# First hand-synchronised version: top-2 mixture of experts with residual, then quaternion rotation, split over five engines

A Trainium2 kernel in raw Bass, reviewed for correctness before it was run.

## The reference

~~~python
import numpy as np
import jax
import jax.numpy as jnp
def _softmax(x, axis=-1):
    return jax.nn.softmax(x, axis=axis)
def _gelu(x):
    return jax.nn.gelu(x, approximate=True)
def _silu(x):
    return jax.nn.silu(x)
def _sigmoid(x):
    return jax.nn.sigmoid(x)
def _layernorm(x, axis=-1, eps=1e-05):
    m = jnp.mean(x, axis=axis, keepdims=True)
    v = jnp.var(x, axis=axis, keepdims=True)
    return (x - m) / jnp.sqrt(v + eps)
def _scatter_add(tgt, idx, src, axis=0):
    return tgt.at[idx].add(src)
def _segment_sum(src, seg, n):
    return jax.ops.segment_sum(src, seg, n)
kernel_name = 'mk_cond_resid_d2_seqx_r8_23d0c1'
def setup_inputs(seed: int=0):
    np.random.seed(seed)
    _w = jnp.asarray
    def _rec_inputs():
        import jax
        import jax.numpy as jnp
        _rk = jax.random.key(seed)
        x = -0.0002928 + 1 * jax.random.normal(jax.random.fold_in(_rk, 1), (2, 512, 128), jnp.float32)
        _lenS = 512 - jax.random.randint(jax.random.fold_in(_rk, 7), (2,), 0, max(1, 512 // 4) + 1, jnp.int32)
        _lenS2 = 512 - jax.random.randint(jax.random.fold_in(_rk, 8), (2,), 0, max(1, 512 // 4) + 1, jnp.int32)
        cond_256 = -0.106481 + 1.03144 * jax.random.normal(jax.random.fold_in(_rk, 11), (2, 32), jnp.float32)
        return (x, cond_256)
    x, cond_256 = _rec_inputs()
    def _L0_cond_setup():
        import jax, jax.numpy as jnp
        import numpy as np
        TOP_K = 2
        EPS = 1e-06
        B, S, H, G, E, M = (2, 256, 128, 32, 8, 256)
        key = jax.random.key(seed)
        ks = jax.random.split(key, 16)
        s_h = 1.0 / np.sqrt(H)
        s_g = 1.0 / np.sqrt(G)
        s_m = 1.0 / np.sqrt(M)
        return {'x': jax.random.normal(ks[0], (B, S, H), jnp.float32), 'genre_embed': jax.random.normal(ks[1], (B, 1, G), jnp.float32), 'rms_w': jnp.ones((H,), jnp.float32), 'wg_W': jax.random.normal(ks[2], (H, E), jnp.float32) * s_h, 'wg_b': jnp.zeros((E,), jnp.float32), 'gg_W': jax.random.normal(ks[3], (G, E), jnp.float32) * s_g, 'gg_b': jnp.zeros((E,), jnp.float32), 'W1': jax.random.normal(ks[4], (E, H, M), jnp.float32) * s_h, 'b1': jnp.zeros((E, M), jnp.float32), 'W2': jax.random.normal(ks[5], (E, M, M), jnp.float32) * s_m, 'b2': jnp.zeros((E, M), jnp.float32), 'W3': jax.random.normal(ks[6], (E, M, H), jnp.float32) * s_m, 'b3': jnp.zeros((E, H), jnp.float32)}
    _L0_cond_all = _L0_cond_setup()
    _L0_cond_in = {k: v for k, v in _L0_cond_all.items() if k in ('rms_w', 'wg_W', 'wg_b', 'gg_W', 'gg_b', 'W1', 'b1', 'W2', 'b2', 'W3', 'b3')}
    del _L0_cond_all
    def _L1_cond_setup():
        import jax, jax.numpy as jnp
        import numpy as np
        EPS = 1e-08
        def hamilton(q1, q2):
            w1, x1, y1, z1 = (q1[..., i, :] for i in range(4))
            w2, x2, y2, z2 = (q2[..., i, :] for i in range(4))
            w = w1 * w2 - x1 * x2 - y1 * y2 - z1 * z2
            x = w1 * x2 + x1 * w2 + y1 * z2 - z1 * y2
            y = w1 * y2 - x1 * z2 + y1 * w2 + z1 * x2
            z = w1 * z2 + x1 * y2 - y1 * x2 + z1 * w2
            return jnp.stack([w, x, y, z], axis=-2)
        def _normalize(q):
            return q / jnp.sqrt(jnp.sum(q * q, axis=0, keepdims=True) + EPS)
        key = jax.random.key(seed)
        k1, k2, k3, k4 = jax.random.split(key, 4)
        B, T, d_model = (4, 512, 128)
        quat_dim = d_model // 4
        x = jax.random.normal(k1, (B, T, d_model), dtype=jnp.float32)
        q_left = jax.random.normal(k2, (4, quat_dim), dtype=jnp.float32)
        q_right = jax.random.normal(k3, (4, quat_dim), dtype=jnp.float32)
        spectral_gate = jax.random.uniform(k4, (1, 1, 1, quat_dim), dtype=jnp.float32)
        return {'x': x, 'q_left': q_left, 'q_right': q_right, 'spectral_gate': spectral_gate}
    _L1_cond_all = _L1_cond_setup()
    _L1_cond_in = {k: v for k, v in _L1_cond_all.items() if k in ('q_right', 'spectral_gate')}
    del _L1_cond_all
    return {'x': x, 'cond_256': cond_256, 'L0_cond_rms_w': _L0_cond_in['rms_w'], 'L0_cond_wg_W': _L0_cond_in['wg_W'], 'L0_cond_wg_b': _L0_cond_in['wg_b'], 'L0_cond_gg_W': _L0_cond_in['gg_W'], 'L0_cond_gg_b': _L0_cond_in['gg_b'], 'L0_cond_W1': _L0_cond_in['W1'], 'L0_cond_b1': _L0_cond_in['b1'], 'L0_cond_W2': _L0_cond_in['W2'], 'L0_cond_b2': _L0_cond_in['b2'], 'L0_cond_W3': _L0_cond_in['W3'], 'L0_cond_b3': _L0_cond_in['b3'], 'L1_cond_q_right': _L1_cond_in['q_right'], 'L1_cond_spectral_gate': _L1_cond_in['spectral_gate']}
def reference(x, cond_256, L0_cond_rms_w, L0_cond_wg_W, L0_cond_wg_b, L0_cond_gg_W, L0_cond_gg_b, L0_cond_W1, L0_cond_b1, L0_cond_W2, L0_cond_b2, L0_cond_W3, L0_cond_b3, L1_cond_q_right, L1_cond_spectral_gate):
    import jax
    import jax.numpy as jnp
    def _L0_cond_ref(x, genre_embed, rms_w, wg_W, wg_b, gg_W, gg_b, W1, b1, W2, b2, W3, b3):
        import jax, jax.numpy as jnp
        import numpy as np
        TOP_K = 2
        EPS = 1e-06
        E = W1.shape[0]
        var = jnp.mean(x * x, axis=-1, keepdims=True)
        xn = rms_w * (x * jax.lax.rsqrt(var + EPS))
        gate = xn @ wg_W + wg_b + (genre_embed @ gg_W + gg_b)
        gate_w = jax.nn.softmax(gate, axis=-1)
        topk_w, topk_i = jax.lax.top_k(gate_w, TOP_K)
        cw = jnp.sum(jax.nn.one_hot(topk_i, E, dtype=x.dtype) * topk_w[..., None], axis=-2)
        h1 = jax.nn.relu(jnp.einsum('bsh,ehm->bsem', x, W1) + b1)
        h2 = jax.nn.relu(jnp.einsum('bsem,emn->bsen', h1, W2) + b2)
        out_e = jnp.einsum('bsen,enh->bseh', h2, W3) + b3
        return jnp.einsum('bseh,bse->bsh', out_e, cw)
    def _L1_cond_ref(x, q_left, q_right, spectral_gate):
        import jax, jax.numpy as jnp
        import numpy as np
        EPS = 1e-08
        def hamilton(q1, q2):
            w1, x1, y1, z1 = (q1[..., i, :] for i in range(4))
            w2, x2, y2, z2 = (q2[..., i, :] for i in range(4))
            w = w1 * w2 - x1 * x2 - y1 * y2 - z1 * z2
            x = w1 * x2 + x1 * w2 + y1 * z2 - z1 * y2
            y = w1 * y2 - x1 * z2 + y1 * w2 + z1 * x2
            z = w1 * z2 + x1 * y2 - y1 * x2 + z1 * w2
            return jnp.stack([w, x, y, z], axis=-2)
        def _normalize(q):
            return q / jnp.sqrt(jnp.sum(q * q, axis=0, keepdims=True) + EPS)
        B, T, d_model = x.shape
        quat_dim = d_model // 4
        x_quat = x.reshape(B, T, 4, quat_dim)
        x_spectral = jnp.fft.fft(x_quat, axis=1)
        x_filtered = jnp.fft.ifft(x_spectral * spectral_gate, axis=1).real.astype(x.dtype)
        q_left_n = _normalize(q_left)
        q_right_n = _normalize(q_right)
        conj_sign = jnp.array([1.0, -1.0, -1.0, -1.0], dtype=x.dtype)[:, None]
        q_right_conj = q_right_n * conj_sign
        x_right = hamilton(x_filtered, q_right_conj)
        x_rotated = hamilton(q_left_n, x_right)
        return x_rotated.reshape(B, T, d_model)
    x = x + _L0_cond_ref(x, cond_256[:, None, :], L0_cond_rms_w, L0_cond_wg_W, L0_cond_wg_b, L0_cond_gg_W, L0_cond_gg_b, L0_cond_W1, L0_cond_b1, L0_cond_W2, L0_cond_b2, L0_cond_W3, L0_cond_b3)
    x = x + _L1_cond_ref(x, cond_256, L1_cond_q_right, L1_cond_spectral_gate)
    return x
_drawn_inputs = setup_inputs
def setup_inputs(seed=0):
    import zlib
    import numpy as np
    out = dict(_drawn_inputs(seed))
    spreads = {'L0_cond_rms_w': (1.0, 0.2),
     'L0_cond_wg_b': (0.0, 0.1),
     'L0_cond_gg_b': (0.0, 0.1),
     'L0_cond_b1': (0.0, 0.346),
     'L0_cond_b2': (0.0, 0.1),
     'L0_cond_b3': (0.0, 0.1)}
    factors = {}
    for name, (base, spread) in spreads.items():
        noise = np.random.default_rng([zlib.crc32(name.encode()), seed]).standard_normal(out[name].shape)
        drawn = base * np.exp(spread * noise) if base else spread * noise
        out[name] = jnp.asarray(drawn.astype(out[name].dtype))
    for name, factor in factors.items():
        out[name] = (out[name] * factor).astype(out[name].dtype)
    return out
~~~

## The kernel

A first version; none has passed the check yet.

The kernel computes the gated eight-expert MLP and its residual with activations kept transposed. It then folds the constant spectral gate, both quaternion products and the second residual into one 128×128 matrix `mix`, applied by a final matmul. Expert matmuls use float32r with a high/low split (three products) for near-fp32 accuracy. Weights, biases and routing rows are double-buffered, and layers 1, 2 and 3 of successive (expert, batch) units are pipelined across PE, ACT and DVE. Output leaves in half-batches so that copy and store overlap the last matmuls.

~~~python
from contextlib import ExitStack
import numpy as np
import concourse.bass as bass
from concourse import mybir
F32 = mybir.dt.float32
F32R = mybir.dt.float32r
ACT = mybir.ActivationFunctionType
ALU = mybir.AluOpType
AX = mybir.AxisListType
P = 128
B, S, H = 2, 512, 128
E, M, G = 8, 256, 32
MC = M // P
TB = S // P
T = B * TB
QC = 4
QD = H // QC
UNITS = E * B
RMS_EPS = 1e-6
NORM_EPS = 1e-8
BELOW_ALL = -3.0e38
W1_AT = 0
W2_AT = [M, 2 * M]
W3_AT = [3 * M, 3 * M + H]
W_COLS = 3 * M + MC * H
W_HALF = W_COLS // 2
SMALL = {}
_at = 0
for _name, _width in (("rms_w", 1), ("wg_W", E), ("q_right", QC), ("q_left", 2), ("gate", 1), ("rank", E),
                      ("right_sign", QC), ("left_sign", QC * QC), ("channel", QD), ("ident", P)):
    SMALL[_name] = (_at, _at + _width)
    _at += _width
SMALL_COLS = _at
def moe_rotate(nc, x_t, small, gate_rows, weights, biases, b3, out):
    cw_dram = nc.dram_tensor("cw_dram", [E, T * P], F32, kind="Internal").ap()
    ctx = ExitStack()
    with ctx:
        def sb(name, shape, dt=F32):
            return ctx.enter_context(nc.sbuf_tensor(name, shape, dt))
        def pb(name):
            return ctx.enter_context(nc.psum_tensor(name, [P, 512], F32))
        def sem(name):
            return ctx.enter_context(nc.semaphore(name))
        xT = sb("xT", [P, B, S])
        x_hi = sb("x_hi", [P, B, S], F32R)
        x_lo = sb("x_lo", [P, B, S], F32R)
        x_sq = sb("x_sq", [P, B, S])
        sm = sb("sm", [P, SMALL_COLS])
        gr = sb("gr", [G + 2, B + E])
        b3_sb = sb("b3_sb", [E, H])
        w_raw = [sb(f"w_raw{i}", [P, W_COLS]) for i in range(2)]
        w_hi = [sb(f"w_hi{i}", [P, W_COLS], F32R) for i in range(2)]
        w_lo = [sb(f"w_lo{i}", [P, W_COLS], F32R) for i in range(2)]
        bias = [sb(f"bias{i}", [P, 2 * MC]) for i in range(2)]
        cw_all = [sb(f"cw_all{i}", [P, T * P]) for i in range(2)]
        h1 = sb("h1", [P, MC, S])
        h1_hi = [sb(f"h1_hi{b}", [P, MC, S], F32R) for b in range(B)]
        h1_lo = [sb(f"h1_lo{b}", [P, MC, S], F32R) for b in range(B)]
        z2 = sb("z2", [P, MC, S])
        h2_hi = [sb(f"h2_hi{b}", [P, MC, S], F32R) for b in range(B)]
        h2_lo = [sb(f"h2_lo{b}", [P, MC, S], F32R) for b in range(B)]
        x1T = sb("x1T", [P, B, S])
        out_sb = sb("out_sb", [P, B, S])
        ones = sb("ones", [P, 1])
        minus_half = sb("minus_half", [P, T])
        wg_s = sb("wg_s", [P, E])
        ms = sb("ms", [P, T])
        rinv = sb("rinv", [P, T])
        logit = sb("logit", [P, T, E])
        top = sb("top", [P, T])
        below = sb("below", [P, T, E])
        prob = sb("prob", [P, T, E])
        key = sb("key", [P, T, E])
        best = sb("best", [P, T])
        first = sb("first", [P, T, E])
        rest = sb("rest", [P, T, E])
        second = sb("second", [P, T, E])
        total = sb("total", [P, T])
        scale = sb("scale", [P, T])
        cw = sb("cw", [P, E, T])
        cw_rows = sb("cw_rows", [E * T, P])
        cw_e = sb("cw_e", [E, T * P])
        q_sq = sb("q_sq", [P, QC + 2])
        q_pair = sb("q_pair", [P, 3])
        q_sum = sb("q_sum", [P, 2])
        q_norm = sb("q_norm", [P, 2])
        q_scale = sb("q_scale", [P, 1])
        right = sb("right", [P, QC])
        turned = sb("turned", [P, QC, QC])
        turned2 = sb("turned2", [P, QC, 2])
        turned1 = sb("turned1", [P, QC])
        part_a = sb("part_a", [P, QC])
        part_b = sb("part_b", [P, QC])
        coef = sb("coef", [P, QC])
        rot = sb("rot", [P, QC, QD])
        mix = sb("mix", [P, P])
        ps1 = [pb(f"ps1_{c}") for c in range(MC)]
        ps2 = [pb(f"ps2_{m}") for m in range(MC)]
        acc = [pb(f"acc{b}") for b in range(B)]
        misc = [pb(f"misc{b}") for b in range(B)]
        gate_ps = misc[0][:, 0:T * E].rearrange("p (t e) -> p t e", e=E)
        ssq_ps = misc[0][:, T * E:T * E + T]
        gbias_ps = misc[0][:, 128:128 + B * E]
        cwT_ps = misc[1][0:E * T, 0:P]
        def small_at(name):
            a, z = SMALL[name]
            return sm[:, a:z]
        rank_bc = small_at("rank").unsqueeze(1).to_broadcast([P, T, E])
        ident = small_at("ident")
        x_in = [sem(f"x_in{b}") for b in range(B)]
        small_in = sem("small_in")
        gr_in = sem("gr_in")
        b3_in = sem("b3_in")
        raw_in = [sem(f"raw_in{i}") for i in range(2)]
        bias_in = [sem(f"bias_in{i}") for i in range(2)]
        cw_in = [sem(f"cw_in{i}") for i in range(2)]
        cw_out = sem("cw_out")
        cw_e_in = sem("cw_e_in")
        out_done = sem("out_done")
        x_sq_done = sem("x_sq_done")
        x_hi_done = sem("x_hi_done")
        x_lo_done = sem("x_lo_done")
        wg_ready = sem("wg_ready")
        gate_done = sem("gate_done")
        ms_done = sem("ms_done")
        rinv_done = sem("rinv_done")
        below_done = sem("below_done")
        prob_done = sem("prob_done")
        cw_done = sem("cw_done")
        cwT_done = sem("cwT_done")
        cw_rows_done = sem("cw_rows_done")
        w_hi_done = sem("w_hi_done")
        w_lo_done = sem("w_lo_done")
        l1_done = sem("l1_done")
        h1_act = sem("h1_act")
        h1_lo_done = sem("h1_lo_done")
        l2_done = sem("l2_done")
        z2_done = sem("z2_done")
        h2_hi_done = sem("h2_hi_done")
        h2_lo_done = sem("h2_lo_done")
        l3_done = sem("l3_done")
        mix_done = sem("mix_done")
        x1_done = sem("x1_done")
        fin_done = sem("fin_done")
        out_ready = sem("out_ready")
        dve_order = sem("dve_order")
        pool_order = sem("pool_order")
        block = ctx.enter_context(nc.Block())
        LOOPS = 3
        def unit(k, s):
            return 4 * k + s, 2 * k + s // 2, (s // 2) % 2, s % 2
        @block.sync
        def _(sp):
            sp.dma_start(sm[:, :], small).then_inc(small_in, 16)
            sp.dma_start(xT[:, 0, :], x_t[:, 0, :]).then_inc(x_in[0], 16)
            sp.dma_start(xT[:, 1, :], x_t[:, 1, :]).then_inc(x_in[1], 16)
            sp.dma_start(gr[:, :], gate_rows).then_inc(gr_in, 16)
            for e in range(2):
                sp.dma_start(bias[e][:, :], biases[e]).then_inc(bias_in[e], 16)
            sp.dma_start(w_raw[1][:, :], weights[1]).then_inc(raw_in[1], 16)
            sp.dma_start(b3_sb[:, :], b3).then_inc(b3_in, 16)
            sp.wait_ge(cw_rows_done, 1)
            sp.dma_start(cw_dram.rearrange("e (t p) -> (e t) p", p=P), cw_rows[:, :]).then_inc(cw_out, 16)
            sp.wait_ge(cw_out, 16)
            for e in range(2):
                sp.dma_start(cw_all[e][:, :], cw_dram[e:e + 1, :].to_broadcast([P, T * P])).then_inc(cw_in[e], 16)
            sp.dma_start(cw_e[:, :], cw_dram).then_inc(cw_e_in, 16)
            with sp.Fori(0, E // 2 - 1) as k:
                for i in range(2):
                    e = 2 * k + i
                    sp.wait_ge(w_lo_done, 2 * e + 2)
                    sp.dma_start(w_raw[i][:, :], weights[bass.ds(e + 2, 1), :, :].rearrange("a p c -> (a p) c")).then_inc(raw_in[i], 16)
                    sp.wait_ge(z2_done, 2 * MC * (e + 1))
                    sp.dma_start(cw_all[i][:, :], cw_dram[bass.ds(e + 2, 1), :].to_broadcast([P, T * P])).then_inc(cw_in[i], 16)
                    sp.dma_start(bias[i][:, :], biases[bass.ds(e + 2, 1), :, :].rearrange("a p c -> (a p) c")).then_inc(bias_in[i], 16)
            for b in range(B):
                rows = out[b].rearrange("(t p) h -> p t h", p=P)
                for h in range(2):
                    t = slice(h * TB // 2, (h + 1) * TB // 2)
                    sp.wait_ge(out_ready, 2 * b + h + 1)
                    sp.dma_start(rows[:, t, :], out_sb[:, b, :].rearrange("p (t h) -> p t h", h=H)[:, t, :]).then_inc(out_done, 16)
            sp.wait_ge(out_done, 16 * 2 * B)
        @block.gpsimd
        def _(pool):
            count = [0]
            def then(ins):
                ins.then_inc(pool_order, 1)
                count[0] += 1
                pool.wait_ge(pool_order, count[0])
            tt = nc.gpsimd.tensor_tensor
            nc.gpsimd.memset(ones[:, :], 1.0).then_inc(wg_ready, 1)
            then(nc.gpsimd.memset(minus_half[:, :], -0.5))
            pool.wait_ge(small_in, 16)
            nc.gpsimd.tensor_scalar(wg_s[:, :], small_at("wg_W"), small_at("rms_w"), 1.0, ALU.mult, ALU.mult).then_inc(wg_ready, 1)
            pool.wait_ge(ms_done, 1)
            tt(rinv[:, :], ms[:, :], minus_half[:, :], ALU.pow).then_inc(rinv_done, 1)
            qr, ql = small_at("q_right"), small_at("q_left")
            tt(q_sq[:, 0:QC], qr, qr, ALU.mult)
            then(tt(q_sq[:, QC:QC + 2], ql, ql, ALU.mult))
            then(tt(q_pair[:, :], q_sq[:, 0:QC + 2:2], q_sq[:, 1:QC + 2:2], ALU.add))
            tt(q_sum[:, 0:1], q_pair[:, 0:1], q_pair[:, 1:2], ALU.add)
            then(nc.gpsimd.tensor_copy(q_sum[:, 1:2], q_pair[:, 2:3]))
            then(nc.gpsimd.tensor_scalar(q_sum[:, :], q_sum[:, :], NORM_EPS, 1.0, ALU.add, ALU.mult))
            then(tt(q_norm[:, :], q_sum[:, :], minus_half[:, 0:2], ALU.pow))
            then(tt(q_scale[:, :], q_norm[:, 0:1], q_norm[:, 1:2], ALU.mult))
            then(tt(q_scale[:, :], q_scale[:, :], small_at("gate"), ALU.mult))
            then(tt(right[:, :], qr, small_at("right_sign"), ALU.mult))
            then(tt(turned[:, :, :], small_at("left_sign").rearrange("p (i k) -> p i k", k=QC),
                    right[:, :].unsqueeze(1).to_broadcast([P, QC, QC]), ALU.mult))
            then(tt(turned2[:, :, :], turned[:, :, 0:2], turned[:, :, 2:4], ALU.add))
            then(tt(turned1[:, :], turned2[:, :, 0], turned2[:, :, 1], ALU.add))
            nc.gpsimd.tensor_scalar(part_a[:, :], right[:, :], ql[:, 0:1], q_scale[:, 0:1], ALU.mult, ALU.mult)
            then(nc.gpsimd.tensor_scalar(part_b[:, :], turned1[:, :], ql[:, 1:2], q_scale[:, 0:1], ALU.mult, ALU.mult))
            then(tt(coef[:, :], part_a[:, :], part_b[:, :], ALU.add))
            then(tt(rot[:, :, :], small_at("channel").unsqueeze(1).to_broadcast([P, QC, QD]),
                    coef[:, :].unsqueeze(2).to_broadcast([P, QC, QD]), ALU.mult))
            tt(mix[:, :], rot[:, :, :].rearrange("p i d -> p (i d)"), ident, ALU.add).then_inc(mix_done, 1)
        @block.scalar
        def _(act):
            fn = nc.scalar.activation
            def split_hi(k, s, half):
                _, e, i, _ = unit(k, s)
                cols = slice(half * W_HALF, (half + 1) * W_HALF)
                act.wait_ge(raw_in[i], 16 * (k + s // 4 + 1))
                if s >= 4:
                    if half == 0:
                        act.wait_ge(l2_done, MC * B * (e - 1))
                    else:
                        act.wait_ge(l3_done, B * (e - 1))
                fn(w_hi[i][:, cols], w_raw[i][:, cols], ACT.Copy).then_inc(w_hi_done, 1)
            def layer1_out(k, s):
                u, e, i, b = unit(k, s)
                if s % 2 == 0:
                    act.wait_ge(bias_in[i], 16 * (k + s // 4 + 1))
                for c in range(MC):
                    act.wait_ge(l1_done, MC * u + c + 1)
                    if s >= 1:
                        act.wait_ge(h1_lo_done, MC * (u - 1) + c + 1)
                    fn(h1[:, c, :], ps1[c][:, :], ACT.Relu, bias=bias[i][:, c:c + 1]).then_inc(h1_act, 1)
                    if s >= 2:
                        act.wait_ge(l2_done, MC * (u - 1))
                    fn(h1_hi[b][:, c, :], ps1[c][:, :], ACT.Relu, bias=bias[i][:, c:c + 1]).then_inc(h1_act, 1)
            def layer2_out(k, s):
                u, e, i, b = unit(k, s)
                for m in range(MC):
                    act.wait_ge(z2_done, MC * u + m + 1)
                    if s >= 2:
                        act.wait_ge(l3_done, u - 1)
                    fn(h2_hi[b][:, m, :], z2[:, m, :], ACT.Relu).then_inc(h2_hi_done, 1)
            def step(k, s):
                if not (isinstance(k, int) and 4 * k + s + 1 >= UNITS):
                    layer1_out(k, s + 1)
                if not (isinstance(k, int) and 4 * k + s + 2 >= UNITS):
                    split_hi(k, (s // 2 + 1) * 2, s % 2)
                layer2_out(k, s)
            act.dma_start(w_raw[0][:, :], weights[0]).then_inc(raw_in[0], 16)
            for b in range(B):
                act.wait_ge(x_in[b], 16)
                fn(x_sq[:, b, :], xT[:, b, :], ACT.Square).then_inc(x_sq_done, 1)
                if b == 0:
                    fn(x_hi[:, b, :], xT[:, b, :], ACT.Copy).then_inc(x_hi_done, 1)
                    split_hi(0, 0, 0)
            fn(x_hi[:, 1, :], xT[:, 1, :], ACT.Copy).then_inc(x_hi_done, 1)
            split_hi(0, 0, 1)
            layer1_out(0, 0)
            act.wait_ge(below_done, 1)
            fn(prob[:, :, :], below[:, :, :], ACT.Exp).then_inc(prob_done, 1)
            act.wait_ge(cwT_done, 1)
            fn(cw_rows[:, :], cwT_ps, ACT.Copy).then_inc(cw_rows_done, 1)
            step(0, 0)
            with act.Fori(0, LOOPS) as k:
                for s in range(1, 5):
                    step(k, s)
            for s in range(1, 4):
                step(LOOPS, s)
            for b in range(B):
                for h in range(2):
                    cols = slice(h * S // 2, (h + 1) * S // 2)
                    act.wait_ge(fin_done, 2 * b + h + 1)
                    fn(out_sb[:, b, cols], misc[b][:, cols], ACT.Copy).then_inc(out_ready, 1)
        @block.vector
        def _(dve):
            count = [0]
            def then(ins):
                ins.then_inc(dve_order, 1)
                count[0] += 1
                dve.wait_ge(dve_order, count[0])
            tt, stt = nc.vector.tensor_tensor, nc.vector.scalar_tensor_tensor
            def bc(row):
                return row[:, :].unsqueeze(2).to_broadcast([P, T, E])
            def x_low(b):
                dve.wait_ge(x_hi_done, b + 1)
                tt(x_lo[:, b, :], xT[:, b, :], x_hi[:, b, :].bitcast(F32), ALU.subtract).then_inc(x_lo_done, 1)
            def split_lo(k, s, half):
                _, e, i, _ = unit(k, s)
                cols = slice(half * W_HALF, (half + 1) * W_HALF)
                dve.wait_ge(w_hi_done, 2 * e + half + 1)
                tt(w_lo[i][:, cols], w_raw[i][:, cols], w_hi[i][:, cols].bitcast(F32), ALU.subtract).then_inc(w_lo_done, 1)
            def layer1_low(k, s):
                u, e, i, b = unit(k, s)
                for c in range(MC):
                    dve.wait_ge(h1_act, 2 * (MC * u + c + 1))
                    tt(h1_lo[b][:, c, :], h1[:, c, :], h1_hi[b][:, c, :].bitcast(F32), ALU.subtract).then_inc(h1_lo_done, 1)
            def layer2_scale(k, s):
                u, e, i, b = unit(k, s)
                if s % 2 == 0:
                    dve.wait_ge(bias_in[i], 16 * (k + s // 4 + 1))
                    dve.wait_ge(cw_in[i], 16 * (k + s // 4 + 1))
                for m in range(MC):
                    dve.wait_ge(l2_done, MC * u + m + 1)
                    stt(z2[:, m, :], ps2[m][:, :], bias[i][:, MC + m:MC + m + 1], cw_all[i][:, b * S:(b + 1) * S],
                        ALU.add, ALU.mult).then_inc(z2_done, 1)
            def layer2_low(k, s):
                u, e, i, b = unit(k, s)
                for m in range(MC):
                    dve.wait_ge(h2_hi_done, MC * u + m + 1)
                    stt(h2_lo[b][:, m, :], z2[:, m, :], 0.0, h2_hi[b][:, m, :].bitcast(F32),
                        ALU.max, ALU.subtract).then_inc(h2_lo_done, 1)
            def step(k, s):
                if not (isinstance(k, int) and 4 * k + s + 1 >= UNITS):
                    layer1_low(k, s + 1)
                if not (isinstance(k, int) and 4 * k + s + 2 >= UNITS):
                    split_lo(k, (s // 2 + 1) * 2, s % 2)
                layer2_scale(k, s)
                layer2_low(k, s)
            x_low(0)
            split_lo(0, 0, 0)
            dve.wait_ge(gate_done, 1)
            nc.vector.tensor_scalar(ms[:, :], ssq_ps, 1.0 / H, RMS_EPS, ALU.mult, ALU.add).then_inc(ms_done, 1)
            x_low(1)
            split_lo(0, 0, 1)
            dve.wait_ge(rinv_done, 1)
            then(tt(logit[:, :, :], gate_ps, bc(rinv), ALU.mult))
            l4 = logit[:, :, :].rearrange("p (b t) e -> p b t e", b=B)
            then(tt(l4, l4, gbias_ps.rearrange("p (b e) -> p b e", b=B).unsqueeze(2).to_broadcast([P, B, TB, E]), ALU.add))
            then(nc.vector.tensor_reduce(top[:, :], logit[:, :, :], AX.X, ALU.max))
            tt(below[:, :, :], logit[:, :, :], bc(top), ALU.subtract).then_inc(below_done, 1)
            dve.wait_ge(below_done, 1)
            then(stt(key[:, :, :], below[:, :, :], 0.0, rank_bc, ALU.is_ge, ALU.mult))
            then(nc.vector.tensor_reduce(best[:, :], key[:, :, :], AX.X, ALU.max))
            then(tt(first[:, :, :], rank_bc, bc(best), ALU.is_equal))
            then(stt(rest[:, :, :], first[:, :, :], BELOW_ALL, below[:, :, :], ALU.mult, ALU.add))
            then(nc.vector.tensor_reduce(top[:, :], rest[:, :, :], AX.X, ALU.max))
            then(tt(rest[:, :, :], rest[:, :, :], bc(top), ALU.is_equal))
            then(tt(key[:, :, :], rest[:, :, :], rank_bc, ALU.mult))
            then(nc.vector.tensor_reduce(best[:, :], key[:, :, :], AX.X, ALU.max))
            then(tt(second[:, :, :], rank_bc, bc(best), ALU.is_equal))
            then(tt(second[:, :, :], first[:, :, :], second[:, :, :], ALU.add))
            dve.wait_ge(prob_done, 1)
            then(nc.vector.tensor_reduce(total[:, :], prob[:, :, :], AX.X, ALU.add))
            then(nc.vector.reciprocal(scale[:, :], total[:, :]))
            then(tt(prob[:, :, :], prob[:, :, :], bc(scale), ALU.mult))
            tt(cw[:, :, :].rearrange("p e t -> p t e"), prob[:, :, :], second[:, :, :], ALU.mult).then_inc(cw_done, 1)
            layer1_low(0, 0)
            step(0, 0)
            with dve.Fori(0, LOOPS) as k:
                for s in range(1, 5):
                    step(k, s)
            for s in range(1, 4):
                step(LOOPS, s)
                if s >= 2:
                    b = s - 2
                    dve.wait_ge(l3_done, UNITS - B + b + 1)
                    tt(x1T[:, b, :], acc[b][:, :], xT[:, b, :], ALU.add).then_inc(x1_done, 1)
        @block.tensor
        def _(pe):
            mm = nc.tensor.matmul
            def product(out_ps, hi_w, lo_w, hi_x, lo_x, start, stop):
                mm(out_ps, hi_w, hi_x, start=start, stop=False)
                mm(out_ps, hi_w, lo_x, start=False, stop=False)
                return mm(out_ps, lo_w, hi_x, start=False, stop=stop)
            def layer1(k, s):
                u, e, i, b = unit(k, s)
                if s % 2 == 0:
                    pe.wait_ge(w_lo_done, 2 * e + 1)
                for c in range(MC):
                    if s >= 1:
                        pe.wait_ge(h1_act, 2 * (MC * (u - 1) + c + 1))
                    w = slice(W1_AT + c * P, W1_AT + (c + 1) * P)
                    product(ps1[c][:, :], w_hi[i][:, w], w_lo[i][:, w], x_hi[:, b, :], x_lo[:, b, :],
                            True, True).then_inc(l1_done, 1)
            def layer2(k, s):
                u, e, i, b = unit(k, s)
                if s % 2 == 0:
                    pe.wait_ge(w_lo_done, 2 * e + 2)
                pe.wait_ge(h1_lo_done, MC * (u + 1))
                for m in range(MC):
                    if s >= 1:
                        pe.wait_ge(z2_done, MC * (u - 1) + m + 1)
                    for c in range(MC):
                        w = slice(W2_AT[c] + m * P, W2_AT[c] + (m + 1) * P)
                        last = product(ps2[m][:, :], w_hi[i][:, w], w_lo[i][:, w], h1_hi[b][:, c, :],
                                       h1_lo[b][:, c, :], c == 0, c == MC - 1)
                    last.then_inc(l2_done, 1)
            def layer3(k, s):
                u, e, i, b = unit(k, s)
                final = isinstance(k, int) and 4 * k + s >= UNITS - B
                for c in range(MC):
                    pe.wait_ge(h2_lo_done, MC * u + c + 1)
                    w = slice(W3_AT[c], W3_AT[c] + H)
                    last = product(acc[b][:, :], w_hi[i][:, w], w_lo[i][:, w], h2_hi[b][:, c, :],
                                   h2_lo[b][:, c, :], False, final and c == MC - 1)
                last.then_inc(l3_done, 1)
            def finish(b):
                pe.wait_ge(x1_done, b + 1)
                for t in range(TB):
                    cols = slice(t * P, (t + 1) * P)
                    last = mm(misc[b][:, cols], x1T[:, b, cols], mix[:, :], start=True, stop=True)
                    if t % 2:
                        last.then_inc(fin_done, 1)
            pe.wait_ge(wg_ready, 2)
            pe.wait_ge(gr_in, 16)
            for b in range(B):
                mm(gbias_ps[:, b * E:(b + 1) * E], gr[:, b:b + 1].to_broadcast([G + 2, P]), gr[:, B:B + E], start=True, stop=True)
            for b in range(B):
                pe.wait_ge(x_in[b], 16)
                pe.wait_ge(x_sq_done, b + 1)
                for t in range(TB):
                    cols = slice(t * P, (t + 1) * P)
                    n = b * TB + t
                    mm(gate_ps[:, n, :], xT[:, b, cols], wg_s[:, :], start=True, stop=True)
                    last = mm(ssq_ps[:, n:n + 1], x_sq[:, b, cols], ones[:, :], start=True, stop=True)
            last.then_inc(gate_done, 1)
            pe.wait_ge(x_lo_done, 1)
            layer1(0, 0)
            pe.wait_ge(cw_done, 1)
            nc.tensor.transpose(cwT_ps, cw[:, :, :].rearrange("p e t -> p (e t)"), ident).then_inc(cwT_done, 1)
            pe.wait_ge(x_lo_done, 2)
            layer1(0, 1)
            layer2(0, 0)
            pe.wait_ge(b3_in, 16)
            pe.wait_ge(cw_e_in, 16)
            for b in range(B):
                mm(acc[b][:, :], b3_sb[:, :], cw_e[:, b * S:(b + 1) * S], start=True, stop=False)
            with pe.Fori(0, LOOPS) as k:
                for s in range(1, 5):
                    layer1(k, s + 1)
                    layer2(k, s)
                    layer3(k, s - 1)
            layer1(LOOPS, 2)
            layer2(LOOPS, 1)
            layer3(LOOPS, 0)
            layer1(LOOPS, 3)
            layer2(LOOPS, 2)
            layer3(LOOPS, 1)
            layer2(LOOPS, 3)
            pe.wait_ge(mix_done, 1)
            layer3(LOOPS, 2)
            finish(0)
            layer3(LOOPS, 3)
            finish(1)
def _small_operands(a):
    j = np.arange(P) // QD
    d = np.arange(P) % QD
    k = np.arange(QC)
    right = np.array([[1, 1, 1, 1], [-1, 1, -1, 1], [-1, 1, 1, -1], [-1, -1, 1, 1]])
    left = np.array([[0, -1, -1, -1], [1, 0, -1, 1], [1, 1, 0, -1], [1, -1, 1, 0]])
    parts = {
        "rms_w": a["L0_cond_rms_w"].reshape(P, 1),
        "wg_W": a["L0_cond_wg_W"],
        "q_right": a["L1_cond_q_right"][k[None, :] ^ j[:, None], d[:, None]],
        "q_left": a["cond_256"][:, d].T,
        "gate": a["L1_cond_spectral_gate"].reshape(QD)[d].reshape(P, 1),
        "rank": np.broadcast_to(np.arange(E, 0, -1), (P, E)),
        "right_sign": right[:, j].T,
        "left_sign": np.broadcast_to(left.reshape(1, -1), (P, QC * QC)),
        "channel": d[:, None] == np.arange(QD)[None, :],
        "ident": np.eye(P),
    }
    out = np.empty((P, SMALL_COLS), np.float32)
    for name, (lo, hi) in SMALL.items():
        out[:, lo:hi] = parts[name]
    return out
def kernel(**inputs):
    import concourse.bacc as _bacc
    from concourse.bass_utils import run_bass_kernel_spmd as _run
    a = {name: np.asarray(v) for name, v in inputs.items()}
    weights = np.empty((E, P, W_COLS), np.float32)
    weights[:, :, W1_AT:W1_AT + M] = a["L0_cond_W1"]
    for c in range(MC):
        weights[:, :, W2_AT[c]:W2_AT[c] + M] = a["L0_cond_W2"][:, c * P:(c + 1) * P]
        weights[:, :, W3_AT[c]:W3_AT[c] + H] = a["L0_cond_W3"][:, c * P:(c + 1) * P]
    biases = np.stack([a["L0_cond_b1"].reshape(E, MC, P), a["L0_cond_b2"].reshape(E, MC, P)], axis=1)
    gate_rows = np.ones((G + 2, B + E), np.float32)
    gate_rows[0:G, 0:B] = a["cond_256"].T
    gate_rows[0:G, B:] = a["L0_cond_gg_W"]
    gate_rows[G, B:] = a["L0_cond_wg_b"]
    gate_rows[G + 1, B:] = a["L0_cond_gg_b"]
    arrays = {
        "x_t": np.ascontiguousarray(a["x"].transpose(2, 0, 1)),
        "small": _small_operands(a),
        "gate_rows": gate_rows,
        "weights": weights,
        "biases": np.ascontiguousarray(biases.reshape(E, 2 * MC, P).transpose(0, 2, 1)),
        "b3": np.ascontiguousarray(a["L0_cond_b3"]),
    }
    nc = _bacc.Bacc("TRN2", target_bir_lowering=False, num_devices=1)
    args = [nc.dram_tensor(name, v.shape, F32, kind="ExternalInput").ap() for name, v in arrays.items()]
    out = nc.dram_tensor("out", (B, S, H), F32, kind="ExternalOutput").ap()
    moe_rotate(nc, *args, out)
    r = _run(nc, [arrays], core_ids=[0])
    return r.results[0]["out"]
~~~

## The check

The check is the build for the chip, then a run in the instruction-level simulator with its race detector on. The run must end, and the outputs must be finite and agree with the reference within bounds. The ways it can end:

A. it passes
B. a data race: two accesses to the same memory (SBUF, PSUM or DRAM) that nothing orders, a PSUM bank conflict among them
C. a semaphore race: a wait that different increments can meet, or an increment or clear that is not ordered with a wait and can change what the wait sees
D. deadlock or hang: instructions wait on each other for ever, whether the build finds the cycle, the simulator stops, or the run times out
E. NaN or inf turns up in an output or on the way
F. wrong values: finite, but they differ from the reference by more than the check allows
G. a read of memory that was never written or still holds another tile's data, or an access out of bounds
H. the build refuses the kernel: no space, an operand or instruction that the hardware rules do not allow, or a check of the builder such as low-precision accumulation
I. the chip stops the program with an error

## The review, before the run

**Unit schedule.** `step(0, 0)`, three trips of s=1..4 and a tail of s=1..3 give units 0, 1..12 and 13..15, so all 16 are covered. The `isinstance(k, int)` guards drop only the work past unit 15.

**Weights.**
- Slot 0 of `raw_in` counts k+1 loads at s=0 and k+2 at s=4. Slot 1 counts k+1 at s=2 and k+2 at s=6. All match `16 * (k + s // 4 + 1)`.
- SP reloads `w_raw` after `w_lo_done` reaches 2e+2, when both splits have read it.
- `split_hi` waits on PE only `if s >= 4`, so the call with s=2, half 1 looks exposed for k≥1. It must follow layer 3 of unit 4k-1. ACT has already run `layer1_out(k, 2)`, and PE issues layer 1 of unit 4k+2 after that layer 3, so `l1_done` covers it.
- The same path covers `layer2_out` at s=1, which also skips its `l3_done` wait.

**Activations.**
- `h1` is rewritten after `h1_lo_done` of u-1.
- `h1_hi[b]` is rewritten after `l2_done` reaches MC*(u-1), which is unit u-2 finished. `h1_lo` follows through `h1_act`.
- `ps1` is guarded by `h1_act`, and `ps2` by `z2_done` of u-1.
- `z2` has one buffer. ACT's read is covered by `h2_hi_done`. DVE's own read in `layer2_low`, followed by its next write, rests on DVE program order alone. An in-order engine makes that write-after-read safe.
- `cw_all` and `bias` reload at `z2_done` of 2*MC*(e+1), which is both units of expert e.

**Deadlock.** PE step s needs DVE step s-1. ACT step s needs PE layer 1 of step s. DVE needs ACT and PE of the same step. In the tail, layer 2 of unit 15 needs only DVE `step(3, 2)`. `finish(0)` needs `x1_done` 1, which DVE signals before `step(3, 3)`. No cycle was found.

**Other ordering.** `cw_dram` is read after `cw_out` reaches 16. DVE reaches `sm` through pool, `wg_ready`, PE and `gate_done`. Dependent DVE routing instructions are signalled with `then`. Unsignalled Pool instructions precede a signalled one on the same in-order engine.

**Space and accumulation.** Eight PSUM banks are used exactly. SBUF use is near 100 KiB per partition. `acc` opens once with the b3 matmul, and later products pass `start=False`. The gate results share `misc[0]` as single-shot groups, read only after `gate_done`.

**Numerics.** Right and left sign tables match the Hamilton products, with q_left rows 2 and 3 clamped to row 1. A frequency-constant gate is a plain channel scale. Ties pick the lowest index through `rank`. `BELOW_ALL` stays finite. Precision is not a worry.

**Builder.** Dynamic `wait_ge` values, `Fori`, Pool `ALU.pow` and a zero-step stationary operand are unproven here, but none contradicts a known rule.

**Least trusted: `finish` against ACT's output copy.** PE writes four 128-column matmuls into `misc[b]`, one 2 KiB bank. `if t % 2: last.then_inc(fin_done, 1)` signals after t=1 and again after t=3. ACT waits `fin_done` for 2*b+h+1, so at h=0 it reads `misc[b][:, 0:256]` once t=1 completes.

Nothing then holds back PE's t=2 and t=3 writes to columns 256:512 of the same bank, on all 128 partitions. The bytes are disjoint, but the bank and quadrants are the same. The Trainium skill's page "PSUM — Partial Sum Buffer" says disjoint columns of one bank × quadrant still collide, and asks for guarding by bank.

For b=0, ACT may be busy with `layer2_out(3, 3)` until PE has finished the bank. For b=1, ACT has probably drained its earlier work and waits on `fin_done` 3, so its read would overlap t=2. In either case no semaphore orders the pair. Every other bank is handed over whole. A detector that tracks only overlapping bytes would miss this.

Chances: A 0.27, B 0.57, C 0.02, D 0.03, E 0.01, F 0.03, G 0.01, H 0.05, I 0.01

Forecast: B

## The result

The version failed with a data race.

~~~text
RaceCondition: Single-core race (core 0)
WRITE(z2) without proper synchronization with prior op READ(z2) which is DVE instruction #31, but this WRITE is only synchronized with DVE instructions through #30.
Prior Instruction I-472 : DVE TensorScalarPtr wait:S[h2_hi_done]>=1 out=[dt.float32r@h2_lo0_set:[[1024, 128], [1, 512]]] in=[dt.float32@z2_set:[[1024, 128], [1, 512]], 0, dt.float32@h2_hi0_set:[[1024, 128], [1, 512]]] op0=AluOpType.max reverse0=False op1=AluOpType.subtract reverse1=False apply_transpose=False is_tensor_scalar_addr=False is_scalar_tensor_tensor=True is_tensor_tensor_scan=False negate_second_output=False  update:S[h2_lo_done]++1
Current Instruction I-515 : DVE TensorScalarPtr wait:S[l2_done]>=R[DVE_tmp_512] out=[dt.float32@z2_set:[[1024, 128], [1, 512]]] in=[dt.float32@ps2_0_set:[[512, 128], [1, 512]], dt.float32@bias0_set+2:[[4, 128], [1, 1]], dt.float32@cw_all0_set+512:[[1024, 128], [1, 512]]] op0=AluOpType.add reverse0=False op1=AluOpType.mult reverse1=False apply_transpose=False is_tensor_scalar_addr=False is_scalar_tensor_tensor=True is_tensor_tensor_scan=False negate_second_output=False  update:S[z2_done]++1
~~~

## The repair

A later version passed the same check. Against the failing version:

~~~diff
--- before.py
+++ after.py
@@ -102,6 +102,7 @@
         ssq_ps = misc[0][:, T * E:T * E + T]
         gbias_ps = misc[0][:, 128:128 + B * E]
         cwT_ps = misc[1][0:E * T, 0:P]
+        fin = [misc[0], misc[1], ps1[0], ps1[1]]
         def small_at(name):
             a, z = SMALL[name]
             return sm[:, a:z]
@@ -277,7 +278,7 @@
                 for h in range(2):
                     cols = slice(h * S // 2, (h + 1) * S // 2)
                     act.wait_ge(fin_done, 2 * b + h + 1)
-                    fn(out_sb[:, b, cols], misc[b][:, cols], ACT.Copy).then_inc(out_ready, 1)
+                    fn(out_sb[:, b, cols], fin[2 * b + h][:, 0:S // 2], ACT.Copy).then_inc(out_ready, 1)
         @block.vector
         def _(dve):
             count = [0]
@@ -308,6 +309,8 @@
                     dve.wait_ge(cw_in[i], 16 * (k + s // 4 + 1))
                 for m in range(MC):
                     dve.wait_ge(l2_done, MC * u + m + 1)
+                    if s >= 1:
+                        dve.wait_ge(h2_lo_done, MC * (u - 1) + m + 1)
                     stt(z2[:, m, :], ps2[m][:, :], bias[i][:, MC + m:MC + m + 1], cw_all[i][:, b * S:(b + 1) * S],
                         ALU.add, ALU.mult).then_inc(z2_done, 1)
             def layer2_low(k, s):
@@ -405,8 +408,10 @@
                 pe.wait_ge(x1_done, b + 1)
                 for t in range(TB):
                     cols = slice(t * P, (t + 1) * P)
-                    last = mm(misc[b][:, cols], x1T[:, b, cols], mix[:, :], start=True, stop=True)
-                    if t % 2:
+                    half = t // (TB // 2)
+                    at = t % (TB // 2) * P
+                    last = mm(fin[2 * b + half][:, at:at + P], x1T[:, b, cols], mix[:, :], start=True, stop=True)
+                    if t % (TB // 2) == TB // 2 - 1:
                         last.then_inc(fin_done, 1)
             pe.wait_ge(wg_ready, 2)
             pe.wait_ge(gr_in, 16)
@@ -448,6 +453,7 @@
             layer3(LOOPS, 2)
             finish(0)
             layer3(LOOPS, 3)
+            pe.wait_ge(h1_act, 2 * MC * UNITS)
             finish(1)
 def _small_operands(a):
     j = np.arange(P) // QD
~~~

## Which parts matter

Each of these was run through the same check:

- the repair without its part at lines 451 to 451 (from `finish(1)`) of the failing version: passed the check
- only the part of the repair at lines 311 to 311 (from `stt(z2[:, m, :], ps2[m][:, :], bias[i][:, MC + m:MC + m + 1], cw_all[i`) of the failing version: failed with a data race ("PsumBankConflict: PSUM bank conflict (core 0): Activation READ(misc0) and the earlier PE WRITE(misc0) both use PSUM bank 6, partitions 0-31, and nothing orders them: the earlier instruction is PE instruction #403 and engine Activation is only synchronized with PE instructions through #401. Two engines may not access one 2048-byte PSUM bank within the same 32-partition quadrant at the same time, reads included and whether or not their bytes overlap (here partitions 0-127 on PE and 0-127 on Activation): the bank is one single-ported RAM per partition and t")
- the repair without its part at lines 280 to 280 (from `fn(out_sb[:, b, cols], misc[b][:, cols], ACT.Copy).then_inc(out_ready,`) of the failing version: read memory that it had not written, or went out of bounds ("RuntimeError: Attempt to read data for psum tensor misc0 (id: 7) accessed memory that's uninitialized")
- the repair without its part at lines 408 to 409 (from `last = mm(misc[b][:, cols], x1T[:, b, cols], mix[:, :], start=True, st`) of the failing version: failed with a data race ("PsumBankConflict: PSUM bank conflict (core 0): Activation READ(misc0) and the earlier PE WRITE(misc0) both use PSUM bank 6, partitions 0-31, and nothing orders them: the earlier instruction is PE instruction #403 and engine Activation is only synchronized with PE instructions through #401. Two engines may not access one 2048-byte PSUM bank within the same 32-partition quadrant at the same time, reads included and whether or not their bytes overlap (here partitions 0-127 on PE and 0-127 on Activation): the bank is one single-ported RAM per partition and t")
- only the part of the repair at lines 105 to 105 (from `def small_at(name):`) of the failing version: failed with a data race, as before
- only the part of the repair at lines 451 to 451 (from `finish(1)`) of the failing version: failed with a data race, as before

## Why

**The fault.** `z2` is a single buffer, `[P, MC, S]`, shared by all sixteen units. For each unit DVE writes it in `layer2_scale` and reads it again in `layer2_low`:

- write: `stt(z2[:, m, :], ps2[m][:, :], ...).then_inc(z2_done, 1)`
- read: `stt(h2_lo[b][:, m, :], z2[:, m, :], 0.0, ...).then_inc(h2_lo_done, 1)`

Before the next unit's write, `layer2_scale` waits on `l2_done` and, at even s, also on `bias_in` and `cw_in`; none of these reports that read. The read's own semaphore, `h2_lo_done`, is awaited only by PE in `layer3`.

**Counting to the message.** DVE compute instructions, numbered from 1:

- #1–#5 are the splits and `ms`.
- #6–#23 are the routing.
- #24–#25 are `layer1_low(0, 0)`.
- `step(0, 0)` then issues #26–#27 (`layer1_low` of unit 1), #28 (`split_lo`), #29–#30 (the unit 0 writes of `z2`) and #31–#32 (the unit 0 reads).

The read named #31 is therefore unit 0, m=0, which agrees with its wait `h2_hi_done>=1`. The flagged write uses `ps2_0`, `bias0_set+2` and `cw_all0_set+512`. That is m=0, slot 0, b=1, so it is s=1. With #31 as the prior read it is unit 1, in trip k=0.

**Why "through #30".** Instruction #32 waits for `h2_hi_done` 2, which ACT raises only after `z2_done` 2, the increment of #30. Later waits add nothing. `l2_done` 3 comes from PE's `layer2(k, s)`, and PE issues that before `layer3(k, s - 1)`, the first place that waits on `h2_lo_done`. No chain through another engine can report #31 as complete, and the checker does not accept DVE program order alone.

The same gap holds by the code for units 1 to 14. Unit 15 is covered, because the `x1T` add before it waits for `l3_done` 15, which follows unit 14's `h2_lo_done`.

**What removes it.** The added `dve.wait_ge(h2_lo_done, MC * (u - 1) + m + 1)` under `if s >= 1` names exactly the previous unit's read of the same half. For unit 1, m=0, it waits for 1, the increment of #31. Run alone, this part ended the `z2` report. It is a real order, not a silencer.

**A second fault behind it.** With that part alone, the check failed on `misc0`. PE issues 399 matmuls and transposes before `finish(0)`, so its t=0..3 are #400–#403. `if t % 2` signals after #401, and ACT then reads `misc[0]`. Nothing orders that read against #402 and #403, which write the same bank.

The repair gives each half of the output its own bank, `fin = [misc[0], misc[1], ps1[0], ps1[1]]`, so the signal now follows the last write of that bank. With TB=4 the new signal condition is true for the same t as `t % 2`.

The write change (lines 408–409) and the read change (line 280) need each other. Without the first, the bank conflict stays. Without the second, ACT reads columns 256:512 of `misc0`, which nothing wrote. The list `fin` serves both.

**What has no part in it.** `pe.wait_ge(h1_act, 2 * MC * UNITS)` is redundant: the repair without it passed. PE's `layer2(LOOPS, 3)` already waits for `h1_lo_done` 32, which DVE raises only after `h1_act` 64.

**Not settled.** The bank repair without the `z2` wait is not run. By order of execution it should fail on `z2` again.

## On a chip

Harm from the `z2` pair is not shown: the Trainium skill's page "VectorE: DVE Perf Modes" measures a same-engine read-after-write as unsafe, and that hazard goes away with one intervening DVE instruction, whereas this is a write-after-read with four between (#32 to #35). The second fault is a chip fault whenever the two accesses overlap in time: the page "PSUM — Partial Sum Buffer" reports `PSUM_COLLISION`, status 1004 and wrong data for colliding reads.

## The review in hindsight

The letter was right, but the forecast rested on the second fault. The review found the failing pair and dismissed it: "DVE's own read in `layer2_low`, followed by its next write, rests on DVE program order alone. An in-order engine makes that write-after-read safe." That program order satisfies the checker was assumed without a line of code to support it.

The code gave a reason for doubt. In the routing section `then` makes DVE wait on `dve_order` for its own instructions, while `layer2_scale` has no wait of that kind. PE's order of `layer2(k, s)` before `layer3(k, s - 1)` showed that `l2_done` could not stand in for `h2_lo_done`.

The `misc[b]` analysis was correct in cause and mechanism: same bank, disjoint bytes, a signal after t=1. The run with only the `z2` wait confirmed it, on b=0. It could only appear later, because unit 1's write of `z2` executes long before `finish(0)`.

## What to carry to other kernels

In a hand-synchronised kernel, a buffer that one engine reads and later overwrites needs a wait that covers the read, such as one on the reader's own semaphore or a chain through another engine that has seen it, or an explicit drain. Program order alone did not pass this check. To test a chain, count which increments the waits before the write, taken together, really imply. When another engine is to read a PSUM bank, check that each write to the same bank and quadrants is ordered before or after that read: finished columns do not make the rest of the bank safe to write.
